# A change to a kernel

A Trainium2 kernel in Tile for eight cores. Each change is traced through the code before it is run; then its result is given, and at the end why.

## The inputs

From the reference program:

~~~python
kernel_name = 'mk_conv_seq_d1_conv_nhwc256_r4_6969c6'
~~~

The reference program's inputs, by name, type and shape, before any split over the cores:

~~~text
x: bfloat16 [16, 56, 56, 64]
L0_conv_mask_h: bfloat16 [8, 56, 56]
L0_conv_mask_w: bfloat16 [8, 56, 56]
L0_conv_pos_w: bfloat16 [3, 3, 1, 64]
L0_conv_pos_b: bfloat16 [64]
L0_conv_ln1_g: bfloat16 [64]
L0_conv_ln1_b: bfloat16 [64]
L0_conv_q_w: bfloat16 [64, 64]
L0_conv_q_b: bfloat16 [64]
L0_conv_k_w: bfloat16 [64, 64]
L0_conv_k_b: bfloat16 [64]
L0_conv_v_w: bfloat16 [64, 64]
L0_conv_v_b: bfloat16 [64]
L0_conv_lepe_w: bfloat16 [5, 5, 1, 64]
L0_conv_lepe_b: bfloat16 [64]
L0_conv_out_w: bfloat16 [64, 64]
L0_conv_out_b: bfloat16 [64]
L0_conv_ln2_g: bfloat16 [64]
L0_conv_ln2_b: bfloat16 [64]
L0_conv_fc1_w: bfloat16 [64, 256]
L0_conv_fc1_b: bfloat16 [256]
L0_conv_fc2_w: bfloat16 [256, 64]
L0_conv_fc2_b: bfloat16 [64]
~~~

## The kernel

This version passes the check below.

~~~python
import math
from concourse import mybir, bass
from concourse.bass_isa import ReduceOp
from concourse.libnrt import PhysicalAddress, get_dma_mask_from_physical, logical_to_physical_core_id
from concourse.kernels.custom_comms.operand import DstId, remote_transfer
AF = mybir.ActivationFunctionType
ALU = mybir.AluOpType
AX = mybir.AxisListType
BF = mybir.dt.bfloat16
F32 = mybir.dt.float32
I32 = mybir.dt.int32
H = 56
NH = 8
CH = 8
NCH = 7
TOK = CH * H
EPS = 1e-6
SCALE = 8 ** -0.5
RANKS = 8
LN_SAFE = 43.0
MASK_SAFE = 62.0
SHIFT = 24.0
VAR_SAFE = 53.0
NEG = -30000.0
def to_rank0(node_id_4, logical):
    phys = lambda lg: logical_to_physical_core_id(lg, node_id_4, trn_type="TRN2")
    me = logical % RANKS
    dst = phys(logical - me)
    masks = [get_dma_mask_from_physical(phys(logical - me + r), dst) for r in range(RANKS)]
    return me, dst, masks[me], sum(bin(m).count("1") for m in masks[1:])
def input_shard_spec():
    return {"x": (("core_a", "core_b", "hbm"), None, None, None)}
def kernel(tc, ins, outs):
    nc = tc.nc
    g = lambda n: ins["L0_conv_" + n][tuple(slice(None) for _ in ins["L0_conv_" + n].shape)]
    out = outs[0]
    mm = nc.tensor.matmul
    V = nc.vector
    S = nc.scalar
    P_ = nc.gpsimd
    E_ = mybir.EngineType
    with (
        tc.sbuf_pool(name="cst", bufs=1) as cst,
        tc.sbuf_pool(name="big", bufs=1) as big,
        tc.sbuf_pool(name="wk", bufs=2) as wk,
        tc.sbuf_pool(name="pp", bufs=4) as ppool,
    ):
        lgcm = tc.psum_pool(name="lg", bufs=2)
        lgp = lgcm.__enter__()
        apcm = tc.psum_pool(name="ap", bufs=4)
        msp = apcm.__enter__()
        mansched = tc.manual_schedule(engines={E_.PE, E_.Activation, E_.DVE})
        mansched.__enter__()
        xt = big.tile([112, 56, 64], BF, name="xt")
        xsrc = ins["x"][:, :, :, :].rearrange("b h w c -> (b h) w c")
        nc.sync.dma_start(out=xt[:, 0:28, :], in_=xsrc[:, 0:28, :])
        nc.sync.dma_start(out=xt[:, 28:56, :], in_=xsrc[:, 28:56, :])
        vrow = {}
        def ld(tile_, base, names, eng):
            r = 0
            for n in names:
                src = g(n)
                if n in ("pos_w", "lepe_w"):
                    src, cnt = src.rearrange("a b o c -> (a b o) c"), (9 if n == "pos_w" else 25)
                elif n == "fc1_b":
                    src, cnt = src.rearrange("(m f) -> m f", m=4), 4
                else:
                    src, cnt = src[None, :], 1
                eng.dma_start(out=tile_[r:r + cnt, 0, :], in_=src)
                vrow[n] = base + r
                r += cnt
        rows0 = cst.tile([10, 2, 64], BF, name="rows0")
        rows1 = cst.tile([5, 2, 64], BF, name="rows1")
        rows2 = cst.tile([34, 2, 64], BF, name="rows2")
        w64 = cst.tile([64, 3, 64], BF, name="w64")
        w64l = cst.tile([64, 5, 64], BF, name="w64l")
        mq = cst.tile([128, 8, 56], BF, name="mq")
        w2s = cst.tile([128, 2, 64], BF, name="w2s")
        ld(rows0, 0, ["pos_w", "pos_b"], S)
        S.preload_act_table_set("natural_log_exp_and_others")
        ld(rows1, 10, ["ln1_g", "ln1_b", "q_b", "k_b", "v_b"], S)
        ident = cst.tile([128, 128], BF, name="ident")
        V.memset(ident[:], 1.0)
        P_.affine_select(out=ident[:], in_=ident[:], compare_op=ALU.is_equal, fill=0.0, base=0,
                         pattern=[[-1, 128]], channel_multiplier=1)
        V.memset(mq[32:64], 0.0)
        V.memset(mq[96:128], 0.0)
        nc.sync.dma_start(out=mq[0:56], in_=g("mask_w").rearrange("n q k -> q n k"))
        nc.sync.dma_start(out=mq[64:120], in_=g("mask_h").rearrange("n q k -> q n k"))
        for i, n in enumerate(["q_w", "k_w", "v_w"]):
            nc.sync.dma_start(out=w64[:, i, :], in_=g(n)[:, :])
        ld(rows2, 15, ["lepe_w", "lepe_b", "out_b", "ln2_g", "ln2_b", "fc1_b", "fc2_b"], nc.sync)
        nc.sync.dma_start(out=w64l[:, 0, :], in_=g("out_w")[:, :])
        nc.sync.dma_start(out=w64l[:, 1:5, :], in_=g("fc1_w").rearrange("c (m f) -> c m f", m=4))
        nc.sync.dma_start(out=w2s[:], in_=g("fc2_w").rearrange("(m f) c -> f m c", m=2))
        hm = cst.tile([128, 4], F32, name="hm")
        P_.memset(hm[:], 1.0)
        for k in range(4):
            hv = hm[32 * k:32 * k + 32, :]
            P_.affine_select(out=hv, in_=hv, compare_op=ALU.is_ge, fill=0.0, base=0,
                             pattern=[[-8, 4]], channel_multiplier=1)
            P_.affine_select(out=hv, in_=hv, compare_op=ALU.is_ge, fill=0.0, base=7,
                             pattern=[[8, 4]], channel_multiplier=-1)
        bm = cst.tile([64, 8, 8], F32, name="bm")
        P_.memset(bm[:], 1.0)
        P_.affine_select(out=bm[:], in_=bm[:], compare_op=ALU.is_ge, fill=0.0, base=0,
                         pattern=[[-8, 8], [0, 8]], channel_multiplier=1)
        P_.affine_select(out=bm[:], in_=bm[:], compare_op=ALU.is_ge, fill=0.0, base=7,
                         pattern=[[8, 8], [0, 8]], channel_multiplier=-1)
        hmz = cst.tile([128, 4], F32, name="hmz")
        inr = cst.tile([128, 1], F32, name="inr")
        attcm = tc.sbuf_pool(name="att", bufs=1)
        att = attcm.__enter__()
        kt = att.tile([128, 64, 64], BF, name="kt")
        qe = att.tile([128, 4, 56, 56], BF, name="qe")
        eq = cst.tile([128, 8, 2, 64], BF, name="eq")
        dwl = cst.tile([128, 2, 3, 3, 128], BF, name="dwl")
        obd = cst.tile([128, 128], BF, name="obd")
        wo4 = cst.tile([128, 4, 2, 64], BF, name="wo4")
        f1 = cst.tile([128, 2, 128], BF, name="f1")
        xp = [big.tile([128, 58, 30], BF, name=f"xp{i}") for i in range(2)]
        vp = big.tile([128, 2, 2, 30, 30], BF, name="vp")
        vs = [att.tile([128, CH, 272], BF, name=f"vs{i}") for i in range(NCH)]
        for sl in (vp[:, :, :, 0:1, :], vp[:, :, :, 29:30, :], vp[:, :, :, 1:29, 0:1], vp[:, :, :, 1:29, 29:30]):
            P_.memset(sl, 0.0)
        P_.memset(kt[:, 0:56, 56:64], 0.0)
        P_.memset(kt[:, 56:64, :], 0.0)
        P_.memset(eq[:, :, :, 56:64], 0.0)
        P_.memset(vs[0][:].rearrange("p a b -> p (a b)").bitcast(F32), 0.0)
        P_.memset(dwl[:].rearrange("p a b c d -> p (a b c d)").bitcast(F32), 0.0)
        for t in vs[1:]:
            P_.memset(t[:].rearrange("p a b -> p (a b)").bitcast(F32), 0.0)
        P_.memset(obd[:], 0.0)
        P_.memset(wo4[:], 0.0)
        warm = msp.tile([128, 4, 128], F32, name="warm", tag="ms")
        def warmup(n):
            for k in range(n):
                mm(warm[:, k % 4], lhsT=ident[:], rhs=ident[:], start=True, stop=True)
        vec = cst.tile([128, 49], F32, name="vec")
        vecb = cst.tile([128, 49], BF, name="vecb")
        vc = lambda n, k=0: vec[:, vrow[n] + k:vrow[n] + k + 1]
        vcb = lambda n, k=0: vecb[:, vrow[n] + k:vrow[n] + k + 1]
        def vecprep(tile_, n, base, dup=True):
            if dup:
                V.tensor_copy(tile_[:, 1, :], tile_[:, 0, :])
            pv = msp.tile([128, 48], F32, name="pv", tag="ms")
            mm(pv[:, 0:n], lhsT=tile_[:], rhs=ident[0:n, 0:n], start=True, stop=True)
            V.tensor_copy(vec[:, base:base + n], pv[:, 0:n])
            V.tensor_copy(vecb[:, base:base + n], pv[:, 0:n])
        for t in xp:
            for sl in (t[:, 0:1, :], t[:, 57:58, :], t[:, 1:57, 0:1], t[:, 1:57, 29:30]):
                V.memset(sl, 0.0)
        dwp = cst.tile([128, 2, 2, 3, 64], BF, name="dwp")
        V.memset(dwp[:].rearrange("p a b c d -> p (a b c d)").bitcast(F32), 0.0)
        avg = cst.tile([128, 128], BF, name="avg")
        V.memset(avg[:], 0.0)
        V.memset(avg[0:64, 0:64], 1.0 / 64)
        V.memset(avg[64:128, 64:128], 1.0 / 64)
        od = cst.tile([128, 2, 2, 2, 8], BF, name="od")
        V.memset(od[:], 0.0)
        for n2 in range(2):
            V.memset(od[0:64, n2, 0, n2, :], 1.0)
            V.memset(od[64:128, n2, 1, n2, :], 1.0)
        ones = cst.tile([128, 1], BF, name="ones")
        V.memset(ones[:], 1.0)
        eps_t = cst.tile([128, 1], F32, name="eps_t")
        V.memset(eps_t[:], EPS)
        shift_t = cst.tile([128, 1], F32, name="shift_t")
        V.memset(shift_t[:], -SHIFT)
        qbd = cst.tile([128, 128], BF, name="qbd")
        kbd = cst.tile([128, 128], BF, name="kbd")
        rid = cst.tile([128, 2, 64], BF, name="rid")
        for t in (qbd, kbd, rid):
            V.memset(t[:], 0.0)
        iid = cst.tile([128, 64], BF, name="iid")
        V.tensor_tensor(iid[:], ident[:, 0:64], ident[:, 64:128], ALU.add)
        for p in range(2):
            V.tensor_copy(rid[64 * p:64 * p + 64, p, :], iid[64 * p:64 * p + 64, :])
        cen = cst.tile([128, 128], BF, name="cen")
        V.tensor_tensor(cen[:], ident[:], avg[:], ALU.subtract)
        id2 = cst.tile([64, 2, 64], BF, name="id2")
        V.tensor_copy(id2[:, 0, :], ident[0:64, 0:64])
        V.tensor_copy(id2[:, 1, :], ident[0:64, 0:64])
        identp = cst.tile([128, 4, 2, 16], BF, name="identp")
        V.tensor_copy(identp[:], ident[:].rearrange("p (i j r) -> p j i r", i=2, j=4))
        def diag(eng, dst, a, K, dx, base):
            hs = slice(64 * a, 64 * a + 64)
            src = vecb[hs, base:base + K * K].rearrange("p (y x) -> p y x", y=K)[:, :, dx:dx + 1]
            eng.tensor_tensor(dst, iid[hs].unsqueeze(1).to_broadcast([64, K, 64]),
                              src.to_broadcast([64, K, 64]), ALU.mult)
        def xpose(q):
            ps = msp.tile([128, 4, 2, 56], F32, name="ms", tag="ms")
            for k in range(4):
                w2 = 4 * q + k
                mm(ps[:, k], lhsT=xt[:, 2 * w2:2 * w2 + 2, :], rhs=ident[0:112, 0:112], start=True, stop=True)
            for i in range(2):
                o_ = xp[i][:, 1:57, 1 + 4 * q:5 + 4 * q].rearrange("p h w -> p w h")
                if i == 0 and q < 3:
                    V.tensor_copy(o_, ps[:, :, i, :])
                else:
                    S.copy(o_, ps[:, :, i, :])
        warmup(20)
        for q in range(3):
            xpose(q)
        vecprep(rows0, 10, 0)
        for q in range(3, 7):
            xpose(q)
        for p in range(2):
            for dx in range(3):
                wpos = p + dx - 1
                pair, a = wpos // 2, wpos % 2
                s = pair + 1 if p == 0 else pair
                diag(V, dwp[64 * a:64 * a + 64, p, s], a, 3, dx, vrow["pos_w"])
        wraw = cst.tile([128, 8, 64], BF, name="wraw")
        wgt = cst.tile([128, 7, 64], BF, name="wgt")
        vg = cst.tile([128, 64], BF, name="vg")
        fb = cst.tile([128, 8], F32, name="fb")
        fbv = cst.tile([128, 2], F32, name="fbv")
        def dense1():
            vecprep(rows1, 5, 10)
            pw = msp.tile([128, 192], F32, name="pw", tag="ms")
            mm(pw[:], lhsT=id2[:], rhs=w64[:], start=True, stop=True)
            V.tensor_copy(wraw[:, 0:3, :], pw[:].rearrange("p (a b) -> p a b", a=3))
            V.tensor_scalar(wgt[:, 0:3, :], wraw[:, 0:3, :], vc("ln1_g"), None, ALU.mult)
        def dense2():
            pwc = msp.tile([128, 3, 64], F32, name="pwc", tag="ms")
            mm(pwc[:], lhsT=cen[:], rhs=wgt[:, 0:3, :], start=True, stop=True)
            pb = msp.tile([128, 8], F32, name="pb", tag="ms")
            for i in range(2):
                hs = slice(64 * i, 64 * i + 64)
                for k in range(3):
                    mm(pb[hs, k:k + 1], lhsT=wraw[hs, k, :], rhs=vcb("ln1_b")[hs], start=True, stop=True)
            for i in range(2):
                hs = slice(64 * i, 64 * i + 64)
                V.tensor_copy(qbd[hs, hs], pwc[hs, 0, :])
                V.tensor_scalar(kbd[hs, hs], pwc[hs, 1, :], SCALE, None, ALU.mult)
            V.tensor_copy(vg[:], pwc[:, 2, :])
            V.tensor_tensor(fb[:, 0:3], pb[:, 0:3], vec[:, vrow["q_b"]:vrow["q_b"] + 3], ALU.add)
        mk = cst.tile([64, 64], BF, name="mk")
        pd = cst.tile([64, 64], F32, name="pd")
        sv = cst.tile([64, 3], F32, name="sv")
        q0 = cst.tile([64, 1], BF, name="q0")
        sb = cst.tile([64, 128], BF, name="sb")
        hb = cst.tile([64, 8], BF, name="hb")
        P_.tensor_copy(hb[:], bm[:, :, 0])
        def spread():
            ps = msp.tile([128, 2, 64], F32, name="gram", tag="ms")
            for k, w in enumerate((qbd, kbd)):
                mm(ps[0:64, k], lhsT=w[0:64, 0:64], rhs=w[0:64, 0:64], start=True, stop=True)
            P_.tensor_copy(q0[:], fb[0:64, 0:1])
            yield
            V.tensor_tensor(mk[:], ps[0:64, 1], bm[:].rearrange("p a b -> p (a b)"), ALU.mult)
            V.tensor_tensor(pd[:], ps[0:64, 0], mk[:], ALU.mult)
            V.tensor_reduce(sv[:, 0:1], pd[:], axis=AX.X, op=ALU.add)
            yield
            ps = msp.tile([128, 1], F32, name="gram2", tag="ms")
            mm(ps[0:64, :], lhsT=mk[:], rhs=q0[:], start=True, stop=True)
            V.tensor_copy(sv[:, 1:2], ps[0:64, :])
            P_.tensor_tensor(sv[:, 1:2], sv[:, 1:2], fb[0:64, 0:1], ALU.mult)
            P_.tensor_tensor(sv[:, 2:3], sv[:, 1:2], sv[:, 0:1], ALU.add)
            P_.tensor_copy(sb[:], sv[:, 2:3].to_broadcast([64, 128]))
            yield
            ps = msp.tile([128, 8], F32, name="gram3", tag="ms")
            mm(ps[:], lhsT=sb[:], rhs=hb[:], start=True, stop=True)
            V.tensor_reduce(inr[:], ps[:], axis=AX.X, op=ALU.max)
            P_.tensor_scalar(inr[:], inr[:], VAR_SAFE, None, ALU.is_le)
            P_.tensor_scalar(hmz[:], hm[:], inr[:, 0:1], None, ALU.mult)
            yield
        def dense3():
            wr = cst.tile([64, 2, 4, 32], BF, name="wr")
            rr1 = cst.tile([5, 2, 4, 32], BF, name="rr1")
            for t_, s_ in ((wr, wraw[0:64, 2, :]), (rr1, rows1[:, 0, :])):
                k = t_.shape[0]
                V.tensor_copy(t_[:], s_.rearrange("p (b c) -> p b c", b=2).unsqueeze(2).to_broadcast([k, 2, 4, 32]))
            pb = msp.tile([128, 2], F32, name="pb2", tag="ms")
            for b in range(2):
                o_ = pb[:, b:b + 1]
                mm(o_, lhsT=wr[:, b].rearrange("p q c -> p (q c)"), rhs=vcb("ln1_b")[0:64], start=True, stop=False)
                mm(o_, lhsT=rr1[:, b].rearrange("p q c -> p (q c)"), rhs=ident[0:5, 4:5], start=False, stop=True)
            V.tensor_copy(fbv[:], pb[:])
        mmax = cst.tile([128, 8], F32, name="mmax")
        mmin = cst.tile([128, 1], F32, name="mmin")
        safe = cst.tile([128, 224], BF, name="safe")
        P_.memset(safe[:], 1.0)
        msub = cst.tile([128, 8, 56], F32, name="msub")
        et = [cst.tile([128, 8, 56], BF, name=f"et{ax}") for ax in range(2)]
        def mask1():
            V.tensor_reduce(mmax[:], mq[:], axis=AX.X, op=ALU.max)
            V.tensor_tensor(msub[:], mq[:], mmax[:].unsqueeze(2).to_broadcast([128, 8, 56]), ALU.subtract)
            S.activation(eq[:, :, 0, 0:56], msub[:], AF.Exp, bias=shift_t[:])
            V.tensor_reduce(mmin[:], msub[:].rearrange("p n k -> p (n k)"), axis=AX.X, op=ALU.min)
            P_.tensor_copy(eq[:, :, 1, 0:56], eq[:, :, 0, 0:56])
        def mask2(ax):
            pe_ = msp.tile([128, 8, 56], F32, name="pe", tag="ms")
            hs = slice(64 * ax, 64 * ax + 56)
            for n in range(8):
                mm(pe_[:, n], lhsT=eq[hs, n], rhs=ident[hs, hs], start=True, stop=True)
            V.tensor_copy(et[ax][:], pe_[:])
        dense1()
        kvb = cst.tile([128, 1], BF, name="kvb")
        ob = cst.tile([128, 1], F32, name="ob")
        operm = cst.tile([128, 128], BF, name="operm")
        vl = cst.tile([128, 2, 26], F32, name="vl")
        vlb = cst.tile([128, 2, 26], BF, name="vlb")
        rl = cst.tile([26, 2, 4, 32], BF, name="rl")
        def rowdup():
            V.tensor_copy(rows2[:, 1, :], rows2[:, 0, :])
            V.tensor_copy(rl[:], rows2[0:26, 0, :].rearrange("p (b c) -> p b c", b=2).unsqueeze(2).to_broadcast([26, 2, 4, 32]))
        def late0():
            vecprep(rows2, 34, 15, dup=False)
            pv = msp.tile([128, 2, 26], F32, name="pv", tag="ms")
            for b in range(2):
                mm(pv[:, b], lhsT=rl[:, b].rearrange("p q c -> p (q c)"), rhs=ident[0:26, 0:26], start=True, stop=True)
            V.tensor_copy(vl[:], pv[:])
            V.tensor_copy(vlb[:], pv[:])
            P_.tensor_copy(id4[:], ident[0:64, 0:64].rearrange("p (b c) -> p b c", b=2).unsqueeze(2).to_broadcast([64, 2, 4, 32]))
            iq = cst.tile([128, 32], BF, name="iq")
            P_.tensor_tensor(iq[:], iid[:, 0:32], iid[:, 32:64], ALU.add)
            span = lambda d: (slice(0, 3), 0, 3) if d == 0 else (slice(0, 2), 1, 2) if d == 1 else (slice(1, 3), 1, 2)
            for b in range(2):
                for sub in range(16):
                    sy, sx, py, px = sub >> 3, sub >> 2 & 1, sub >> 1 & 1, sub & 1
                    q, o = 2 * sy + sx, 2 * py + px
                    (ys, k0, ny), (xs, j0, nx) = span(sy - py), span(sx - px)
                    hs = slice(32 * q, 32 * q + 32)
                    src = vlb[hs, b, 0:25].rearrange("p (y x) -> p y x", y=5)[:, k0::2, j0::2]
                    shp = [32, ny, nx, 32]
                    P_.tensor_tensor(dwl[hs, b, ys, xs, 32 * o:32 * o + 32],
                                     iq[hs].unsqueeze(1).unsqueeze(1).to_broadcast(shp),
                                     src.unsqueeze(3).to_broadcast(shp), ALU.mult)
        def late1():
            pw = ptp.tile([128, 320], F32, name="pw", tag="pt")
            mm(pw[:], lhsT=id2[:], rhs=w64l[:], start=True, stop=True)
            V.tensor_copy(wraw[:, 3:8, :], pw[:].rearrange("p (a b) -> p a b", a=5))
            V.tensor_scalar(wgt[:, 3:7, :], wraw[:, 4:8, :], vc("ln2_g"), None, ALU.mult)
        def late2():
            pwc = ptp.tile([128, 4, 64], F32, name="pwc", tag="pt")
            mm(pwc[:], lhsT=cen[:], rhs=wgt[:, 3:7, :], start=True, stop=True)
            V.tensor_copy(f1[:].rearrange("p m f -> p (m f)"), pwc[:].rearrange("p a b -> p (a b)"))
            for i in range(2):
                hs = slice(64 * i, 64 * i + 64)
                V.tensor_copy(obd[hs, hs], wraw[hs, 3, :])
        def late3():
            pb = ptp.tile([128, 2], F32, name="pb", tag="pt")
            for m in range(2):
                mm(pb[:, m:m + 1], lhsT=wraw[0:64, 4 + 2 * m:6 + 2 * m, :].rearrange("p a b -> p (a b)"),
                   rhs=vcb("ln2_b")[0:64], start=True, stop=True)
            r = vrow["fc1_b"]
            for h in range(2):
                hs = slice(64 * h, 64 * h + 64)
                V.tensor_tensor(fb[hs, 3:5], pb[hs, :], vec[hs, r + h:r + h + 3:2], ALU.add)
            V.tensor_copy(kvb[:], fb[:, 2:3])
        def late4():
            po = ptp.tile([128, 132], F32, name="po", tag="pt")
            mm(po[:, 0:1], lhsT=obd[:], rhs=kvb[:], start=True, stop=True)
            mm(po[:, 4:132], lhsT=identp[:], rhs=obd[:], start=True, stop=True)
            V.tensor_tensor(ob[:], po[:, 0:1], vc("out_b"), ALU.add)
            V.tensor_copy(operm[:], po[:, 4:132])
        id4 = cst.tile([64, 2, 4, 32], BF, name="id4")
        def late5():
            pw = ptp.tile([128, 2, 64], F32, name="pw4", tag="pt")
            for b in range(2):
                mm(pw[:, b], lhsT=id4[:, b].rearrange("p q c -> p (q c)"), rhs=w64l[:, 0, :], start=True, stop=True)
            for q in range(4):
                V.tensor_copy(wo4[32 * q:32 * q + 32, q], pw[32 * q:32 * q + 32])
        x1 = big.tile([128, 56, 56], BF, name="x1")
        vw = big.tile([128, 56, 56], BF, name="vw")
        x2 = big.tile([128, 56, 56], BF, name="x2")
        xh2 = big.tile([128, 56, 56], BF, name="xh2")
        st = {}
        def stats_c(src, key, pc=None):
            if pc is None:
                pc = msp.tile([128, TOK], F32, name="pc", tag="ms")[:]
            mm(pc, lhsT=cen[:], rhs=src, start=True, stop=True)
            def square():
                sq = wk.tile([128, TOK], BF, name="sq", bufs=4)
                S.activation(sq[:], pc, AF.Square)
                st["sq", key] = sq
            return square
        def stats_v(key, pvv=None):
            if pvv is None:
                pvv = msp.tile([128, TOK], F32, name="pvv", tag="ms")[:]
            mm(pvv, lhsT=avg[:], rhs=st["sq", key][:], start=True, stop=True)
            def rstd():
                lv = wk.tile([128, TOK], F32, name="lv")
                S.activation(lv[:], pvv, AF.Ln, bias=eps_t[:])
                rs = wk.tile([128, TOK], BF, name="rs", bufs=3)
                S.activation(rs[:], lv[:], AF.Exp, scale=-0.5)
                st["rs", key] = rs
            return rstd
        def newton(y, x):
            n = x.shape[-1]
            hx, t = (wk.tile([112, 32], F32, name=k)[:, 0:n] for k in ("nhx", "nt"))
            V.tensor_scalar(y.bitcast(I32), x.bitcast(I32), 1, None, ALU.logical_shift_right)
            V.tensor_scalar(y.bitcast(I32), y.bitcast(I32), -1, 0x5F3759DF, ALU.mult, ALU.add)
            V.tensor_scalar(hx, x, -0.5, None, ALU.mult)
            for _ in range(2):
                V.tensor_tensor(t, y, y, ALU.mult)
                V.tensor_tensor(t, t, hx, ALU.mult)
                V.scalar_tensor_tensor(y, t, 1.5, y, ALU.add, ALU.mult)
        def stats_n(cs):
            m = len(cs)
            pool_, tag = (ptp, "pt") if 3 in cs else (plp, "pl")
            nd = pool_.tile([128, 512], F32, name="var", tag=tag)
            for a, c in enumerate(cs):
                sq = st["sq", ("t", c)]
                for k in range(4):
                    x0 = 448 + 8 * a + 2 * k
                    mm(nd[0:112, x0:x0 + 2], lhsT=sq[:, 112 * k:112 * k + 112], rhs=avg[:, 0:128:64],
                       start=True, stop=True)
            def rstd():
                x = wk.tile([112, 32], F32, name="nx")[:, 0:8 * m]
                y = wk.tile([112, 32], F32, name="ny")[:, 0:8 * m]
                V.tensor_scalar(x, nd[0:112, 448:448 + 8 * m], EPS, None, ALU.add)
                newton(y, x)
                for a, c in enumerate(cs):
                    st["y", c] = y[:, 8 * a:8 * a + 8]
            return rstd
        def rb_n(c):
            st["rb", c] = wk.tile([112, 8, 64], BF, name="rb")
            V.tensor_copy(st["rb", c][:], st["y", c].unsqueeze(2).to_broadcast([112, 8, 64]))
        def apply_n(c, w=0):
            rb = st["rb", c]
            nd = ndp.tile([128, 512], F32, name="nd")
            warm_pe(w, nd[:, 0:TOK])
            for k in range(4):
                mm(nd[:, 112 * k:112 * k + 112], lhsT=rb[:, 2 * k:2 * k + 2].rearrange("p i c -> p (i c)"),
                   rhs=ident[0:112, 0:112], start=True, stop=True)
            return lambda: V.tensor_tensor(xh2[:, CH * c:CH * c + CH, :].rearrange("p w h -> p (w h)"), x2f(c),
                                           nd[:, 0:TOK], ALU.mult)
        x1f = lambda c: x1[:, CH * c:CH * c + CH, :].rearrange("p h w -> p (h w)")
        def a_conv(c, p):
            r0 = CH * c
            if p == 0:
                st["px", c] = msp.tile([128, 2, CH, 28], F32, name="px", tag="ms")
            px = st["px", c]
            mats = []
            for s in range(2):
                pair = s - 1 if p == 0 else s
                for dy in range(3):
                    mats.append((dwp[:, p, s, dy, :], dy, pair))
            mats.append((rid[:, p, :], 1, 0))
            for k, (wt, dy, pair) in enumerate(mats):
                for i in range(2):
                    mm(px[64 * i:64 * i + 64, p], lhsT=wt,
                       rhs=xp[i][:, r0 + dy:r0 + dy + CH, 1 + pair:29 + pair],
                       start=(k == 0), stop=(k == len(mats) - 1))
        def a_x1(c):
            x1v = x1[:, CH * c:CH * c + CH, :].rearrange("p h (w a) -> p a h w", a=2)
            V.tensor_scalar(x1v, st["px", c][:], vc("pos_b"), None, ALU.add)
        def a_norm(c):
            xh = wk.tile([128, CH, 56], BF, name="xh")
            V.tensor_tensor(xh[:].rearrange("p h w -> p (h w)"), x1f(c), st["rs", c][:], ALU.mult)
            st["xh", c] = xh
        def a_qk(c):
            r0 = CH * c
            xhf = st["xh", c][:].rearrange("p h w -> p (h w)")
            lg = lgp.tile([128, 2, 512], F32, name="lg")
            pq, pk = lg[:, 0, 0:TOK], lg[:, 1, 0:TOK]
            mm(pq, lhsT=qbd[:], rhs=xhf, start=True, stop=True)
            qb_ = wk.tile([128, CH, 56], BF, name="qb")
            st["qb", c] = qb_
            mm(pk, lhsT=kbd[:], rhs=xhf, start=True, stop=True)
            V.tensor_scalar(qb_[:].rearrange("p h w -> p (h w)"), pq, fb[:, 0:1], None, ALU.add)
            V.tensor_copy(kt[:, r0:r0 + CH, 0:56], pk.rearrange("p (h w) -> p h w", h=CH))
        def a_qe(c, ns, heads=hmz):
            for n in ns:
                V.tensor_scalar(qe[:, n, CH * c:CH * c + CH, :], st["qb", c][:], heads[:, n:n + 1], None, ALU.mult)
        def a_v1(c, pool_=None, tag="ms"):
            xh = st["xh", c]
            pv_ = (pool_ or msp).tile([128, CH, 64], F32, name="pv_", tag=tag)
            for rr in range(CH):
                for i in range(2):
                    hs = slice(64 * i, 64 * i + 64)
                    mm(pv_[64 * i:64 * i + 56, rr], lhsT=xh[hs, rr, :], rhs=vg[hs, :], start=True, stop=True)
            st["pv", c] = pv_
        def a_v2(c):
            xh = st["xh", c]
            lg = lgp.tile([128, 2, 512], F32, name="lg")
            pvp = lg[:, :, 0:224].rearrange("p i (b y x) -> p i b y x", b=2, y=4)
            for b in range(2):
                for q in range(4):
                    for i in range(2):
                        hs = slice(64 * i, 64 * i + 64)
                        mm(pvp[32 * q:32 * q + 32, i, b], lhsT=vg[hs, 32 * b:32 * b + 32],
                           rhs=xh[hs].rearrange("p (y a) (x e) -> p a e y x", a=2, e=2)[:, q // 2, q % 2],
                           start=True, stop=True)
            st["pvp", c] = pvp
        def a_vp(c):
            for b in range(2):
                S.activation(vp[:, :, b, 1 + 4 * c:5 + 4 * c, 1:29], st["pvp", c][:, :, b], AF.Identity, bias=fbv[:, b:b + 1])
        def vevac(vst, pv_, copy, imgs=(0, 1)):
            for i in imgs:
                hs = slice(64 * i, 64 * i + 56)
                o_ = vst[hs].rearrange("p r (n x) -> p r n x", n=2)[:, :, :, 0:128]
                o_ = o_.rearrange("p r n (j y) -> p r n j y", j=4)[:, :, :, :, 16 * i:16 * i + 8]
                copy(o_, pv_[hs].rearrange("p r (j n y) -> p r n j y", j=4, n=2))
        def qk(ax, r0):
            lg = lgp.tile([128, 2, 512], F32, name="lg")
            for rr in range(2):
                r = r0 + rr
                for hf in range(2):
                    for im in range(2):
                        ps_ = slice(64 * im + 32 * hf, 64 * im + 32 * hf + 32)
                        if ax == 0:
                            lhsT, rhs = kt[ps_, r, :], qe[ps_, :, r, :]
                        else:
                            lhsT, rhs = kt[ps_, :, r], qe[ps_, :, :, r]
                        mm(lg[64 * im:64 * im + 64, hf, 224 * rr:224 * rr + 224], lhsT=lhsT, rhs=rhs,
                           start=True, stop=True)
            return lg
        def logits(ax, r0, p2, pr):
            lg = qk(ax, r0)
            p1 = ppool.tile([128, 2, 448], BF, name="p1", bufs=4)
            S.activation(p1[:], lg[:, :, 0:448], AF.Exp)
            def mult():
                e = et[ax][:].rearrange("p (a n) q -> p a (n q)", a=2).unsqueeze(2).to_broadcast([128, 2, 2, 224])
                V.tensor_tensor(p2[:, :, 2 * pr:2 * pr + 2, :], p1[:].rearrange("p a (r x) -> p a r x", r=2), e, ALU.mult)
            return mult
        def av(p2, vst, row, nd):
            for rr in range(4):
                for n2 in range(2):
                    for j in range(4):
                        x0 = 56 * (2 * (j % 2) + n2)
                        mm(nd[32 * j:32 * j + 32, 0, rr, :],
                           lhsT=vst[:, row + rr, 128 * n2 + 32 * j:128 * n2 + 32 * j + 32],
                           rhs=p2[:, j // 2, rr, x0:x0 + 56], start=(n2 == 0), stop=(n2 == 1))
            for n2 in range(2):
                for j in range(4):
                    x0 = 56 * (2 * (j % 2) + n2)
                    mm(nd[32 * j:32 * j + 32, 1, :, :], lhsT=od[:, n2],
                       rhs=p2[:, j // 2, :, x0:x0 + 56], start=(n2 == 0), stop=(n2 == 1))
        def norm1(nd, ls):
            S.activation(ls, nd[:, 1].rearrange("p r q -> p (r q)"), AF.Ln)
            return ls
        def track(ls):
            u = wk.tile([128, 224], F32, name="u")
            P_.tensor_tensor(u[:], ls, ls, ALU.mult)
            v = wk.tile([128, 224], BF, name="v")
            P_.tensor_scalar(v[:], u[:], LN_SAFE * LN_SAFE, None, ALU.is_le)
            P_.tensor_tensor(safe[:], safe[:], v[:], ALU.mult)
        def norm2(nd, ls, dst):
            rr_ = wk.tile([128, 4, 56], F32, name="rr")
            S.activation(rr_[:].rearrange("p r q -> p (r q)"), ls, AF.Exp, scale=-1.0)
            V.tensor_tensor(dst, nd[:, 0], rr_[:], ALU.mult)
        def lepe_steps(pool_, tag, u):
            i, b, hf = u & 1, u >> 1 & 1, u >> 2
            pl = pool_.tile([128, 14, 28], F32, name="pl", tag=tag)
            for k in range(9):
                by, bx = divmod(k, 3)
                mm(pl[:], lhsT=dwl[:, b, by, bx], rhs=vp[:, i, b, by + 14 * hf:by + 14 * hf + 14, bx:bx + 28],
                   start=(k == 0), stop=(k == 8))
                if k == 8:
                    V.tensor_scalar(lep[:, i, b, :, 14 * hf:14 * hf + 14].rearrange("p x y -> p y x"),
                                    pl[:], vl[:, b, 25:26], None, ALU.add)
                yield k
        units = list(range(8))
        def filling():
            while units:
                yield from lepe_steps(plp, "pl", units.pop(0))
                if st.get("hphase"):
                    yield None
        filler = filling()
        def fill(n):
            for _ in range(n):
                if next(filler, None) is None and n < 1000:
                    return
        identv = ident[:].rearrange("p (j i r) -> p i j r", j=4, i=2)
        def h_v(c):
            pt = ptp.tile([128, CH, 64], F32, name="pt", tag="pt")
            for k in range(CH):
                w = CH * c + k
                for i in range(2):
                    mm(pt[64 * i:64 * i + 56, k], lhsT=vw[:, w, :], rhs=identv[:, i], start=True, stop=True)
            st["pt", c] = pt
        ot = big.tile([128, 56, 56], BF, name="ot")
        x2f = lambda c: x2[:, CH * c:CH * c + CH, :].rearrange("p w h -> p (w h)")
        def t1a(c):
            w0 = CH * c
            pool_, tag = (ptp, "pt") if c == 3 else (plp, "pl")
            pp_ = pool_.tile([128, CH, 56], F32, name="pp_", tag=tag)
            mm(pp_[:], lhsT=operm[:], rhs=ot[:, w0:w0 + CH, :], start=True, stop=False)
            ppv = pp_[:].rearrange("p (x e) (y a) -> p a e x y", e=2, a=2)
            for b in range(2):
                for q in range(4):
                    for i in range(2):
                        mm(ppv[64 * i:64 * i + 64, q // 2, q % 2], lhsT=wo4[:, q, b, :],
                           rhs=lep[:, i, b, 4 * c:4 * c + 4, :], start=False, stop=(b == 1 and q == 3))
            def residual():
                V.scalar_tensor_tensor(x2[:, w0:w0 + CH, :], pp_[:], ob[:, 0:1],
                                       x1[:, :, w0:w0 + CH].rearrange("p h w -> p w h"), ALU.add, ALU.add)
            return residual
        def t1d(c):
            V.tensor_tensor(xh2[:, CH * c:CH * c + CH, :].rearrange("p w h -> p (w h)"), x2f(c), st["rs", ("t", c)][:], ALU.mult)
        lep = big.tile([128, 2, 2, 28, 28], BF, name="lep")
        NG = 2 * NCH
        p2s = {}
        def do_logits(n):
            g, pr = divmod(n, 2)
            ax, m = divmod(g, NG)
            if pr == 0:
                p2s[g] = ppool.tile([128, 2, 4, 224], BF, name="p2", bufs=5)
            return logits(ax, 4 * m + 2 * pr, p2s[g], pr)
        for t in range(NCH):
            c, b, z = t, t - 1, t - 2
            a_conv(c, 0)
            a_conv(c, 1)
            if b >= 0:
                stats_v(b)()
            a_x1(c)
            if t in (1, 2):
                next(spr)
            if z >= 0:
                a_qk(z)
                a_v1(z)
            sq_ = stats_c(x1f(c), c)
            sq_()
            if z >= 0:
                a_v2(z)
                a_vp(z)
            if b >= 0:
                a_norm(b)
            if z >= 0:
                a_qe(z, range(4))
                vevac(vs[z], st["pv", z], S.copy)
            if t == 0:
                dense2()
                spr = spread()
                next(spr)
            if t == 1:
                next(spr)
            if t == 1:
                dense3()
                rowdup()
                mask1()
            if t == 2:
                late0()
            if t in (3, 4):
                mask2(t - 3)
        b, z = NCH - 1, NCH - 2
        tail = (k for u in (units.pop(0), units.pop(0)) for k in lepe_steps(msp, "ms", u))
        steps = lambda n: [next(tail) for _ in range(n)]
        stats_v(b)()
        a_qk(z)
        a_v1(z)
        a_v2(z)
        steps(5)
        a_vp(z)
        m0 = do_logits(0)
        a_norm(b)
        steps(4)
        a_qe(z, range(4))
        a_qk(b)
        m0()
        a_v1(b)
        vevac(vs[z], st["pv", z], S.copy)
        m1 = do_logits(1)
        a_v2(b)
        a_vp(b)
        a_qe(b, (0, 1))
        m1()
        steps(3)
        m2 = do_logits(2)
        steps(3)
        vevac(vs[b], st["pv", b], S.copy)
        a_qe(b, (2, 3))
        m2()
        m3 = do_logits(3)
        steps(3)
        m3()
        apcm.__exit__(None, None, None)
        ndcm = tc.psum_pool(name="nd", bufs=2, reuse_waits="tile")
        ndp = ndcm.__enter__()
        plcm = tc.psum_pool(name="pl", bufs=1, reuse_waits="tile")
        plp = plcm.__enter__()
        ptcm = tc.psum_pool(name="pt", bufs=1, reuse_waits="tile")
        ptp = ptcm.__enter__()
        nds = {}
        def do_av(g):
            nds[g] = ndp.tile([128, 512], F32, name="nd")[:, 0:448].rearrange("p (a r q) -> p a r q", a=2, r=4)
            av(p2s.pop(g), vs[g % NG // 2], 4 * (g % 2), nds[g])
        def do_norm1(g):
            nds[g] = nds[g], norm1(nds[g], wk.tile([128, 224], F32, name="ls", bufs=4)[:])
            track(nds[g][1])
        def normdst(g):
            ax, m = divmod(g, NG)
            return vw[:, :, 4 * m:4 * m + 4].rearrange("p w h -> p h w") if ax == 0 else ot[:, 4 * m:4 * m + 4, :]
        def do_norm2(g):
            norm2(*nds.pop(g), normdst(g))
        def rnorm(g):
            nd = nds.pop(g)
            rr_ = wk.tile([128, 4, 56], F32, name="rr")
            V.reciprocal(rr_[:], nd[:, 1])
            V.tensor_tensor(normdst(g), nd[:, 0], rr_[:], ALU.mult)
            for op, lim in ((ALU.is_le, LN_SAFE), (ALU.is_ge, -LN_SAFE)):
                v = wk.tile([128, 224], BF, name="v")
                P_.tensor_scalar(v[:], rr_[:].rearrange("p r q -> p (r q)"), math.exp(lim), None, op)
                P_.tensor_tensor(safe[:], safe[:], v[:], ALU.mult)
        def t1step(t):
            if 0 <= t - 2:
                t1d(t - 2)
            lg = lgp.tile([128, 2, 512], F32, name="lg")
            acts = [stats_c(x2f(t), ("t", t), lg[:, 0, 0:TOK])]
            if 0 <= t - 1:
                acts.append(stats_v(("t", t - 1), lg[:, 1, 0:TOK]))
            for f in acts:
                f()
        def t1sq(c):
            pool_, tag = (ptp, "pt") if c == 4 else (plp, "pl")
            return stats_c(x2f(c), ("t", c), pool_.tile([128, TOK], F32, name="pc", tag=tag)[:])
        def warm_pe(n, dst=None):
            if dst is None:
                dst = ptp.tile([128, TOK], F32, name="warm", tag="pt")[:]
            for _ in range(n):
                mm(dst, lhsT=ident[:], rhs=x2f(0), start=True, stop=True)
        outv = out[:, :, :, :].rearrange("b h w c -> h b (w c)")
        def open_late():
            st["latecm"] = tc.sbuf_pool(name="late", bufs=1, reuse_waits="tile")
            late = st["late"] = st["latecm"].__enter__()
            st["res"] = [late.tile([112, 2, 4, 64], BF, name=f"res{c}") for c in range(NCH)]
            st["ev"] = [late.tile([112, RANKS - 1, 512], BF, name=f"ev{c}") for c in range(NCH)]
        def fc1(c, m):
            if m == 0:
                st["gl", c] = st["late"].tile([128, 2, 2, TOK], BF, name="gl", bufs=2)
            lg = lgp.tile([128, 2, 512], F32, name="lg")
            for i in range(2):
                hs = slice(64 * i, 64 * i + 64)
                mm(lg[:, i, 0:TOK], lhsT=f1[hs, m, :], rhs=xh2[hs, CH * c:CH * c + CH, :], start=True, stop=True)
            return lambda: S.activation(st["gl", c][:, m], lg[:, :, 0:TOK], AF.Gelu, bias=fb[:, 3 + m:4 + m])
        def fc2(c, w=0):
            gl = st["gl", c]
            pr = ndp.tile([128, 512], F32, name="nd")[:, 0:448]
            warm_pe(w, pr)
            pr = pr.rearrange("p (k a h) -> p k a h", k=4, a=2)
            perm = lambda ap: ap.rearrange("p (a k) h -> p k a h", a=2)
            for m in range(3):
                for i in range(2):
                    o_ = pr[64 * i:64 * i + 64]
                    if m < 2:
                        mm(o_, lhsT=w2s[:, m, :], rhs=perm(gl[:, m, i, :].rearrange("p (w h) -> p w h", w=CH)),
                           start=(m == 0), stop=False)
                    else:
                        mm(o_, lhsT=ident[:, 64 * i:64 * i + 64], rhs=perm(x2[:, CH * c:CH * c + CH, :]),
                           start=False, stop=True)
            def bias():
                rc = st["rc", c] = st["late"].tile([128, 4, 2, 56], BF, name="rc", bufs=2)
                V.tensor_scalar(rc[:], pr, vc("fc2_b"), None, ALU.add)
            return bias
        def fin(c):
            rc = st["rc", c]
            pT = ptp.tile([128, 4, 128], F32, name="pT", tag="pt")
            for k in range(4):
                mm(pT[0:112, k], lhsT=rc[:, k].rearrange("p a h -> p (a h)"), rhs=ident[:], start=True, stop=True)
            return lambda: S.copy(st["res"][c][:].rearrange("p b k c -> p k b c"),
                   pT[0:112].rearrange("p k (b c) -> p k b c", b=2))
        def send(cc, c):
            res, ev = st["res"][c], st["ev"][c]
            for arm in tc.SwitchCoreId([E_.Pool, E_.SP], n=256):
                me, dst, mask, total = to_rank0(arm.node_id_4 & 1, arm.logical % 128)
                x0 = 64 * CH * c
                if me == 0:
                    for a in range(2):
                        nc.gpsimd.dma_start(out=outv[:, 0:2, x0 + 256 * a:x0 + 256 * a + 256],
                                          in_=res[56 * a:56 * a + 56].rearrange("p b k c -> p b (k c)"))
                    cc.wait_inc(cc.sems[c], total, acquire=[ev[:]])
                    for a in range(2):
                        nc.sync.dma_start(out=outv[:, 2:2 * RANKS, x0 + 256 * a:x0 + 256 * a + 256],
                                          in_=ev[56 * a:56 * a + 56].rearrange("p r (b x) -> p (r b) x", b=2))
                else:
                    pa = PhysicalAddress.from_phys(dst)
                    cc.remote_dma_fused([remote_transfer(
                        dst_ids=[DstId(rid=arm.pa.rid, pnc=pa.pnc)], dma_engine_mask=mask,
                        remote_sem=cc.sems[c].sem, src=res[:].rearrange("p b k c -> p (b k c)"), dst=ev[:, me - 1, :])])
        sched = {}
        N2 = 4 * NG
        NT2 = N2 + 3
        for a in range(2 * NG):
            n0 = 2 * a + 3 if a < NG else min(2 * a + 8, N2 + a - 2 * NG + 4)
            d1, d2 = (1, 2) if n0 < N2 else (1, 1)
            for d, f in ((0, do_av), (d1, do_norm1), (d2, do_norm2)):
                if a < 2 * NG - 2 or d == 0:
                    sched.setdefault(n0 + d, []).append((f, a))
        A = (N2 - 3, N2 - 1, N2, N2 + 1, N2 + 2)
        for t in range(4):
            sched.setdefault(A[t] + 1, []).append((t1step, t))
        for c, n0 in enumerate(A):
            sched.setdefault(n0, []).append((lambda c: t1a(c)(), c))
        for c in range(NCH):
            n0 = min(2 * (NG + 2 * c + 2) + 1, N2 - 1)
            sched.setdefault(n0, []).append((h_v, c))
            for i in range(2):
                sched.setdefault(n0 + i, []).append((lambda c, i=i: vevac(vs[c], st["pt", c], V.tensor_copy, (i,)), c))
        for k, f in enumerate((late1, late2, late3, late4, late5)):
            sched.setdefault(10 + 3 * k, []).append((lambda _, f=f: f(), 0))
        for n in range(3, NT2):
            if 4 <= n < 4 * NG:
                do_logits(n)()
            if n == N2 - 5:
                fill(1000)
            for f, a in sched.get(n, ()):
                f(a)
            if n == 2 * NG:
                st["hphase"] = True
            if n < 2 * NG and n % 2 == 0:
                fill(3)
            elif n >= 2 * NG and n % 2 == 1:
                fill(3)
        attcm.__exit__(None, None, None)
        open_late()
        fl = cst.tile([128, 1], F32, name="fl")
        fls = cst.tile([128, RANKS], F32, name="fls")
        amin = cst.tile([128, 1], F32, name="amin")
        flag = cst.tile([1, 1], I32, name="flag")
        def my_flag():
            V.tensor_reduce(amin[:], safe[:], axis=AX.X, op=ALU.min)
            V.scalar_tensor_tensor(fl[:], mmin[:], -MASK_SAFE, amin[:], ALU.is_ge, ALU.mult)
            V.tensor_tensor(fl[:], fl[:], inr[:], ALU.mult)
        def all_flags():
            fb_ = cst.tile([128, 1], BF, name="fb_")
            V.tensor_reduce(fb_[:], fls[:], axis=AX.X, op=ALU.min)
            cnt = ptp.tile([128, 1], F32, name="cnt", tag="pt")
            mm(cnt[0:1, :], lhsT=fb_[:], rhs=ones[:], start=True, stop=True)
            V.tensor_copy(flag[:], cnt[0:1, :])
        with tc.collective(replica_groups=[list(range(RANKS))], shared_outs=[t[:] for t in st["ev"]] + [fls[:]],
                           sems=NCH + 1) as cc:
            snd = lambda c: send(cc, c)
            do_av(2 * NG - 1)
            rnorm(2 * NG - 2)
            t1sq(4)()
            for m in range(2):
                fc1(0, m)()
            t1a(5)()
            t1d(2)
            rnorm(2 * NG - 1)
            warm_pe(4)
            t1sq(5)()
            for m in range(2):
                fc1(1, m)()
            rstd34 = stats_n((3, 4))
            fc2(0)()
            rstd34()
            res6 = t1a(6)
            gl2 = [fc1(2, 0)]
            fin(0)()
            snd(0)
            gl2.append(fc1(2, 1))
            for f in gl2:
                f()
            fc2(1)()
            res6()
            rb_n(3)
            fin(1)()
            snd(1)
            t1sq(6)()
            apply_n(3)()
            rb_n(4)
            rc2 = fc2(2)
            gl3 = [fc1(3, m) for m in range(2)]
            rc2()
            gl3[0]()
            fin(2)()
            snd(2)
            gl3[1]()
            apply_n(4)()
            rstd56 = stats_n((5, 6))
            for m in range(2):
                fc1(4, m)()
            rc3 = fc2(3)
            rstd56()
            rb_n(5)
            rb_n(6)
            xh5 = apply_n(5, 3)
            rc3()
            xh5()
            fin(3)()
            snd(3)
            for m in range(2):
                fc1(5, m)()
            rc4 = fc2(4)
            xh6 = apply_n(6)
            rc4()
            xh6()
            fin(4)()
            snd(4)
            for m in range(2):
                fc1(6, m)()
            my_flag()
            cc.remote_dma_broadcast_einops(fls[:], fl[:], remote_sem=cc.sems[NCH], repeat="R p f -> S p (R f)")
            fc2(5, 2)()
            fin(5)()
            snd(5)
            fc2(6, 3)()
            fin(6)()
            snd(6)
            cc.wait_inc(cc.sems[NCH], 16, acquire=[fls[:]])
            all_flags()
        st["latecm"].__exit__(None, None, None)
        nsafe = nc.values_load(flag[0:1, 0:1], min_val=0, max_val=128)
        with tc.If(nsafe < 128):
            attcm = tc.sbuf_pool(name="att2", bufs=1)
            att = attcm.__enter__()
            kt = att.tile([128, 64, 64], BF, name="kt")
            qe = att.tile([128, 4, 56, 56], BF, name="qe")
            vs = [att.tile([128, CH, 272], BF, name=f"vs{i}") for i in range(NCH)]
            V.memset(kt[:], 0.0)
            for t in vs:
                P_.memset(t[:].rearrange("p a b -> p (a b)").bitcast(F32), 0.0)
            mt = [att.tile([128, 8, 56], F32, name=f"mt{ax}") for ax in range(2)]
            md = att.tile([128, 8, 2, 64], BF, name="md")
            V.memset(md[:, :, :, 56:64], NEG)
            for a in range(2):
                V.tensor_copy(md[:, :, a, 0:56], mq[:])
            for ax in range(2):
                hs = slice(64 * ax, 64 * ax + 56)
                pm = plp.tile([128, 8, 56], F32, name="pm", tag="pl")
                for n in range(8):
                    mm(pm[:, n], lhsT=md[hs, n], rhs=ident[hs, hs], start=True, stop=True)
                V.tensor_copy(mt[ax][:], pm[:])
            for c in range(NCH):
                stats_c(x1f(c), c, plp.tile([128, TOK], F32, name="pc", tag="pl")[:])()
                stats_v(c, plp.tile([128, TOK], F32, name="pvv", tag="pl")[:])()
                a_norm(c)
                a_qk(c)
                a_qe(c, range(4), hm)
                a_v1(c, ptp, "pt")
                vevac(vs[c], st["pv", c], V.tensor_copy)
            for g in range(2 * NG):
                ax, m = divmod(g, NG)
                if ax and m % 2 == 0:
                    h_v(m // 2)
                    vevac(vs[m // 2], st["pt", m // 2], V.tensor_copy)
                p2 = ppool.tile([128, 2, 4, 224], BF, name="p2", bufs=5)
                for pr in range(2):
                    lg = qk(ax, 4 * m + 2 * pr)
                    z = att.tile([128, 2, 448], F32, name="z")
                    for hf in range(2):
                        V.tensor_tensor(z[:, hf].rearrange("p (r x) -> p r x", r=2),
                                        lg[:, hf, 0:448].rearrange("p (r x) -> p r x", r=2),
                                        mt[ax][:, 4 * hf:4 * hf + 4].rearrange("p n q -> p (n q)")
                                        .unsqueeze(1).to_broadcast([128, 2, 224]), ALU.add)
                    for hf in range(2):
                        for i in range(2):
                            hs, ho = slice(64 * i, 64 * i + 64), slice(64 - 64 * i, 128 - 64 * i)
                            zi = att.tile([128, 448], F32, name="zi")
                            zm = att.tile([128, 448], F32, name="zm")
                            V.tensor_copy(zi[hs], z[hs, hf])
                            V.memset(zi[ho], NEG)
                            P_.partition_all_reduce(zm[:], zi[:], 128, ReduceOp.max)
                            V.tensor_tensor(z[hs, hf], z[hs, hf], zm[hs], ALU.subtract)
                    S.activation(p2[:, :, 2 * pr:2 * pr + 2, :], z[:].rearrange("p a (r x) -> p a r x", r=2), AF.Exp)
                p2s[g] = p2
                do_av(g)
                nds[g] = nds[g], norm1(nds[g], wk.tile([128, 224], F32, name="ls", bufs=4)[:])
                do_norm2(g)
            for c in range(NCH):
                t1a(c)()
                stats_c(x2f(c), ("t", c), plp.tile([128, TOK], F32, name="pc", tag="pl")[:])()
                stats_v(("t", c), plp.tile([128, TOK], F32, name="pvv", tag="pl")[:])()
                t1d(c)
            attcm.__exit__(None, None, None)
            open_late()
            with tc.collective(replica_groups=[list(range(RANKS))], shared_outs=[t[:] for t in st["ev"]], sems=NCH) as cc:
                cc.wait_entry_barrier(synchronizes=[t[:] for t in st["ev"]])
                for c in range(NCH):
                    for m in range(2):
                        fc1(c, m)()
                    fc2(c)()
                    fin(c)()
                    send(cc, c)
            st["latecm"].__exit__(None, None, None)
        ptcm.__exit__(None, None, None)
        plcm.__exit__(None, None, None)
        ndcm.__exit__(None, None, None)
        mansched.__exit__(None, None, None)
        lgcm.__exit__(None, None, None)
~~~

## The check

Each version is built for the chip and then run in the instruction-level simulator with its race detector on. The run must end, and the outputs must be finite and agree with the reference within bounds. A version can fail by a data race, a semaphore race, a deadlock, NaN or inf, wrong values, a read of memory that it has not written, or a refusal by the build. The simulator fills memory that was never written with NaN and refuses most reads of bytes that still belong to an earlier tile. Tile gives a tile its slot at its first write; tiles of one tag take their slots in the order in which the code first writes them, while other ready work may be reordered; a deadlock over slots is found when the kernel is built.

## Change 1, to the kernel above

~~~diff
--- before.py
+++ after.py
@@ -786,7 +786,7 @@
         for c, n0 in enumerate(A):
             sched.setdefault(n0, []).append((lambda c: t1a(c)(), c))
         for c in range(NCH):
-            n0 = min(2 * (NG + 2 * c + 2) + 1, N2 - 1)
+            n0 = min(2 * (NG + 2 * c + 2) + 1, N2 + 2 * c - 15)
             sched.setdefault(n0, []).append((h_v, c))
             for i in range(2):
                 sched.setdefault(n0 + i, []).append((lambda c, i=i: vevac(vs[c], st["pt", c], V.tensor_copy, (i,)), c))
~~~

### Trace

1. There is one hunk with one line. In the `for c in range(NCH)` loop that fills `sched`, the cap on `n0` goes from `N2 - 1` to `N2 + 2 * c - 15`. It moves the steps of `h_v(c)` (reads `vw`, writes the PSUM tile `pt` of tag "pt", pool `ptp`, bufs=1) and of the two `vevac` halves (read `pt`, write `vs[c]`). No shape, semaphore, tile or operand is new.

2. The numbers are NG = 14 and N2 = 56. The first term is 33+4c: 33, 37, 41, 45, 49, 53, 57. The old cap was 55, giving 33, 37, 41, 45, 49, 53, 55. The new cap is 41+2c: 41, 43, 45, 47, 49, 51, 53. The new minimum is 33, 37, 41, 45, 49, 51, 53. Only c=5 (53 to 51) and c=6 (55 to 53) move, both earlier. The second halves land at 52 and 54. The loop covers n = 3..58, so no entry falls outside it.

3. Is `vw` complete when `h_v(5)` reads it at 51? `normdst` for ax=0 writes `vw[:, :, 4 * m:4 * m + 4]`, so every w needs all 14 first-axis groups. For a=13, `n0 = 2*13+3 = 29` and d2 = 2, so `do_norm2(13)` runs at 31. The earliest `h_v`, c=0, is at 33, and 51 and 53 lie well after it. All of `vw` is written.

4. Does the earlier `vevac` overwrite a `vs[c]` that an earlier reader still needs? `do_av(g)` reads `vs[g % NG // 2]`. `vs[5]` serves g=10, 11 at steps 23 and 25, then g=24, 25. `vs[6]` serves g=12, 13 at 27 and 29, then g=26, 27. The first-axis reads are issued more than twenty steps before 51, and Tile tracks the write-after-read between PE and DVE.

5. Is the new content there before the second-axis reads? For a=24, min(56, 56) = 56; for a=25, min(58, 57) = 57; for a=26, min(60, 58) = 58; a=27 gets 59, past the loop, and is called inside the collective as `do_av(2 * NG - 1)`. The copies of `vs[5]` end at 52, before 56; those of `vs[6]` end at 54, before 58. The middle trip is unchanged: c=3 at 45, 46, read by a=20 at 48.

6. The tag "pt" has one slot. Can a later tile need it while `vevac(…, (1,))` is still to come? That would park PE on a DVE copy placed later under the manual schedule. Sequence of "pt" users: `late1`..`late5` at 10, 13, 16, 19, 22; c=0 at 33–34; c=1 at 37–38; c=2 at 41–42; c=3 at 45–46; c=4 at 49–50; c=5 at 51–52; c=6 at 53–54; `t1a(3)` at A[3] = 57. The pairs abut but never share a step: c=4's second half is issued at 50, before `h_v(5)` at 51, and c=5's at 52, before `h_v(6)` at 53. So each release precedes the next claim in code order.

7. Does another "pt" user sit at 51–54? `t1a(0)` at 53 takes `plp`, since only c == 3 selects `ptp`. `t1step(0)` at 54 takes `lgp`. `fill(1000)` at 51 takes `plp`, tag "pl". `do_av` takes `ndp`. None touches "pt".

8. Could the DVE order close a cycle at 53? The list holds `do_norm1(22)`, `t1a(0)` with its residual, then `h_v(6)` and `vevac(6, 0)`. The residual waits for PE matmuls issued before `h_v(6)`; the copy waits for `h_v(6)`. At 54 come `do_norm2(22)`, `do_av(23)`, `t1step(0)`, and `vevac(6, 1)`. `do_av(23)` needs the nd slot of a=21, whose `do_norm2` is at 52. Every dependency points backwards.

9. PSUM collision between PE and DVE on the pt bank: the Trainium skill's PSUM page makes two engines on one bank and quadrant an error. `h_v` finishes its writes before the halves read, the next `h_v` waits for the slot's release, and Tile serialises accesses to a tile across engines. This closes.

10. The riskiest new access is `h_v(6)` claiming the lone "pt" slot at 53, one step after `vevac(5, 1)` at 52; the entry `n0 + i` closes it, and the reads at 56 and 58 come later still. No fault was found; the forecast is that it passes with the same values.

Verdict before the run: it passes the check (chance of passing: 96 in 100).

### Result

The version passed the check.

## Why change 1 passed

A near version deadlocked:

~~~text
concourse.bass_interp.DeadlockException: Deadlock detected!
Tile pp__3469 (needed by I-3470, InstMatmult from kernel.py::582) is waiting for a slot of tag 'pt' of pool 'pt' (bufs=1); all of that tag's slots are held by pt_3390.
If the tiles on a line above must be live at the same time, raise bufs= for their tag or give some of them another tag.
Core 0, ins I-3471, InstMatmult from kernel.py::587 deadlocked waiting for instruction I-3470, InstMatmult from kernel.py::582 to start in instruction I-3471
Core 0, ins I-3472, InstMatmult from kernel.py::587 deadlocked waiting for instruction I-3471, InstMatmult from kernel.py::587 to start in instruction I-3472
[cut]
~~~

From that version to this one:

~~~diff
--- before.py
+++ after.py
@@ -787,5 +787,5 @@
             sched.setdefault(n0, []).append((lambda c: t1a(c)(), c))
         for c in range(NCH):
-            n0 = min(2 * (NG + 2 * c + 2) + 1, N2)
+            n0 = min(2 * (NG + 2 * c + 2) + 1, N2 + 2 * c - 15)
             sched.setdefault(n0, []).append((h_v, c))
             for i in range(2):
~~~

The place most easily broken is the single slot of tag "pt". `h_v(c)` claims it and frees it only after both `vevac` halves, placed at `n0` and `n0 + 1`. `t1a(3)` claims the same slot, since `(ptp, "pt") if c == 3`, at `A[3]` = N2 + 1 = 57.

With `N2 + 2 * c - 15`, c=6 gets min(57, 53) = 53 and its second half lands at 54, three steps before 57. c=5's second half, at 52, precedes `h_v(6)` at 53.

The near version's `N2` cap gives c=6 min(57, 56) = 56, so `vevac(6, 1)` falls at 57 with `t1a(3)`. The `t1a` entries are appended to `sched` before the `h_v` loop's, so `t1a(3)` runs first. Its `pp_` needs the slot held by `pt`. Its `residual()` stands on DVE ahead of the copy that would free `pt`. The schedule is manual for PE and DVE, so neither can pass the other.

The message names this pair: `pp__3469` waits for tag 'pt', held by `pt_3390`. That the missing release is `vevac(6, 1)` is read from the code. The deciding rule, one slot with its last reader placed after the next claimant's consumer, comes from the code and the message. Before the change, the `N2 - 1` cap put the halves at 55 and 56, also clear of 57.

The trace in hindsight. The forecast was right. Step 6 decided it: it listed the "pt" users, with c=6 at 53–54 and `t1a(3)` at 57, and asked whether a later claim precedes the last copy. Steps 7 and 8 then cleared the neighbours at 51 to 54. The recounted starts, 33, 37, 41, 45, 49, 51, 53, and the `do_av` steps 56, 57, 58 and 59 for a=24 to 27 agree with the code. The pass settles the slot question, which is decided when the kernel is built, and leaves the chip not run.

To carry over. When a change moves steps in a manual schedule that share a one-slot tag, list every claimant of the tag with its step and its append order, and check that the last reader of each tile stands before the next claim and its consumers on the same engine.
